# A change to a kernel

A Trainium2 kernel in Tile for eight cores. Each change is traced through the code before it is run; then its result is given, and at the end why.

## The inputs

From the reference program:

~~~python
kernel_name = 'mk_seq_postln_d1_jaxref_r8_859f54'
~~~

The reference program's inputs, by name, type and shape, before any split over the cores:

~~~text
L0_attn_x: bfloat16 [1, 2048, 128]
L0_attn_Wqkv: bfloat16 [1536, 128]
L0_attn_Wo: bfloat16 [128, 512]
L0_ffn_ln_g: bfloat16 [128]
L0_ffn_ln_b: bfloat16 [128]
L0_ffn_aw1: bfloat16 [128, 512]
L0_ffn_ab1: bfloat16 [512]
L0_ffn_aw2: bfloat16 [512, 128]
L0_ffn_ab2: bfloat16 [128]
L0_ffn_gate_w: bfloat16 [128, 6]
L0_ffn_gate_b: bfloat16 [6]
L0_ffn_ew1: bfloat16 [6, 128, 256]
L0_ffn_eb1: bfloat16 [6, 256]
L0_ffn_ew2: bfloat16 [6, 256, 128]
L0_ffn_eb2: bfloat16 [6, 128]
L0_ffn_gens: bfloat16 [4, 128, 128]
L0_ffn_gc_w: bfloat16 [256, 1]
L0_ffn_gc_b: bfloat16 [1]
~~~

## The kernel

This version passes the check below.

~~~python
import numpy as np
import ml_dtypes
from concourse import mybir
import concourse.bass as bass
from concourse.masks import make_identity
BF = mybir.dt.bfloat16
F32 = mybir.dt.float32
F32R = mybir.dt.float32r
I32 = mybir.dt.int32
U32 = mybir.dt.uint32
AF = mybir.ActivationFunctionType
OP = mybir.AluOpType
AX = mybir.AxisListType
ET = mybir.EngineType
T = 2048
D = 128
HD = 64
NEG = -1.0e30
EPS = 1e-5
SAFE = 70.0
LIM = 16.0 * SAFE
EPS2 = EPS * EPS / (1.0 + EPS)
KX = float(np.sqrt(128.0 / (1.0 + EPS)))
K1 = float(np.sqrt(128.0))
B_H = 0
B_AB = 2048
B_EX = 2200
B_EPS = 2976
B_G = 2980
B_W = 3008
CW = 648
def input_shard_spec():
    return {
        "L0_attn_Wqkv": (("core_a", "core_b", "hbm"), None),
        "L0_ffn_gens": (("core_a", "core_b"), None, None),
    }
def _tables():
    bf = ml_dtypes.bfloat16
    pos = np.arange(T, dtype=np.float32)[:, None]
    div = np.exp(np.arange(0, HD, 2, dtype=np.float32) * np.float32(-np.log(10000.0) / HD)).astype(np.float32)
    ang = (pos * div).astype(np.float32)
    pe = np.stack([np.sin(ang), np.cos(ang)], axis=-1).reshape(T, HD)
    pet = np.concatenate([pe.T, pe.T], axis=0)
    c = np.zeros((128, CW), np.float32)
    c[:, 0:128] = np.eye(128)
    s = np.arange(128)[:, None]
    t = np.arange(128)[None, :]
    c[:, 128:256] = np.where(t < s, 0.0, 1.0)
    c[:, 256:384] = np.eye(128) - 1.0 / 128.0
    c[:, 384:512] = np.where(t < s, NEG, 0.0)
    c[:64, 512:576] = 1.0
    c[64:, 576:640] = 1.0
    c[:, 640:648] = np.arange(8)[None, :]
    return np.concatenate([c, pet], axis=1).astype(bf)
def kernel(tc, ins, outs):
    nc = tc.nc
    P = 128
    x = ins["L0_attn_x"]
    out = outs[0]
    tab_d = nc.inline_tensor(_tables(), name="tab")
    pid = nc.sync.partition_id()
    groups = [list(range(8))]
    V = nc.vector
    stt = nc.vector.scalar_tensor_tensor
    mm = nc.tensor.matmul
    with (
        tc.sbuf_pool(name="sb", bufs=1) as sb,
        tc.sbuf_pool(name="wk", bufs=2) as wk,
        tc.sbuf_pool(name="pp", bufs=6) as ppool,
        tc.psum_pool(name="psS", bufs=2) as psS,
        tc.psum_pool(name="psO", bufs=2) as psO,
        tc.psum_pool(name="psM", bufs=2) as psM,
    ):
        with tc.manual_schedule(engines={ET.PE, ET.DVE, ET.Activation, ET.SP, ET.Pool}):
            wT = sb.tile([P, 320], BF, name="wT")
            xT = sb.tile([P, T], BF, name="xT")
            cst = sb.tile([P, CW + T], BF, name="cst")
            pet = cst[:, CW : CW + T]
            wq = sb.tile([96, 2, P], BF, name="wq")
            nc.sync.dma_start_transpose(out=xT[:, 0:512], in_=x[0, 0:512, :])
            nc.scalar.dma_start(out=wq[:], in_=ins["L0_attn_Wqkv"][:, :].rearrange("(n p) e -> p n e", p=96))
            nc.scalar.dma_start(out=pet[:, 0:512], in_=tab_d[:, CW : CW + 512])
            nc.sync.dma_start_transpose(out=xT[:, 512:1024], in_=x[0, 512:1024, :])
            nc.scalar.dma_start(out=pet[:, 512:1024], in_=tab_d[:, CW + 512 : CW + 1024])
            nc.sync.dma_start_transpose(out=xT[:, 1024:2048], in_=x[0, 1024:2048, :])
            nc.sync.dma_start(out=cst[:, 0:CW], in_=tab_d[:, 0:CW])
            nc.sync.dma_start(out=pet[:, 1024:2048], in_=tab_d[:, CW + 1024 : CW + 2048])
            nc.scalar.preload_act_table_set("exp_and_others")
            idt = sb.tile([P, P], BF, name="idt")
            make_identity(nc, idt[:])
            ident = idt[:]
            bz = sb.tile([P, B_W], BF, name="bz")
            nc.gpsimd.memset(bz[:], 0.0)
            nc.gpsimd.memset(bz[0:1, B_EPS : B_EPS + 1], float(np.sqrt(128.0 * EPS2)))
            nc.gpsimd.memset(bz[0:1, B_G : B_G + 8], NEG)
            spare = sb.tile([P, 12, 65], F32, name="spare")
            nc.gpsimd.memset(spare[:], 0.0)
            tri = cst[:, 128:256]
            cent = cst[:, 256:384]
            maskT = cst[:, 384:512]
            wz = sb.tile([P, 512], BF, name="wz")
            V.memset(wz[:], 0.0)
            selqk = sb.tile([P, P], BF, name="selqk")
            V.memset(selqk[:], 0.0)
            V.memset(selqk[0:64, 0:64], 1.0)
            V.memset(selqk[64:128, 64:128], 1.0)
            st_ = {}
            NSQ = 3
            def r32(name):
                return sb.tile([P, 256], F32R, name=name)
            gen = sb.tile([P, 256], BF, name="gen")
            nc.sync.dma_start(out=gen[:, 0:128], in_=ins["L0_ffn_gens"][0, :, :])
            nc.sync.dma_start_transpose(out=gen[:, 128:256], in_=ins["L0_ffn_gens"][0, :, :])
            B1 = r32("B1")
            nc.gpsimd.tensor_scalar(B1[:], gen[:], 1.0 / (1 << NSQ), None, OP.mult)
            idp = sb.tile([P, 256], F32, name="idp")
            nc.gpsimd.tensor_copy(idp[:, 0:128], ident)
            nc.gpsimd.tensor_copy(idp[:, 128:256], ident)
            BI = sb.tile([P, 256], F32, name="BI")
            nc.gpsimd.tensor_tensor(BI[:], B1[:], idp[:], OP.add)
            P1 = sb.tile([P, 256], F32, name="P1")
            nc.gpsimd.tensor_scalar(P1[:], B1[:], 0.25, None, OP.mult)
            nc.gpsimd.tensor_tensor(P1[:], P1[:], idp[:], OP.add)
            st_.update(B1=B1, BI=BI, P1=P1)
            a2T = sb.tile([P, 512], BF, name="a2T")
            nc.sync.dma_start_transpose(out=a2T[:], in_=ins["L0_ffn_aw2"][:, :])
            e2T = sb.tile([P, 1536], BF, name="e2T")
            e2v = ins["L0_ffn_ew2"][:, :, :].rearrange("e h d -> (e h) d")
            nc.sync.dma_start_transpose(out=e2T[:, 0:1024], in_=e2v[0:1024, :])
            nc.sync.dma_start_transpose(out=e2T[:, 1024:1536], in_=e2v[1024:1536, :])
            lsum = sb.tile([P, P], F32, name="lsum")
            V.memset(lsum[:], 0.0)
            V.memset(lsum[0:1, :], 1.0)
            V.memset(lsum[64:65, :], 1.0)
            ones = sb.tile([P, P], BF, name="ones")
            V.memset(ones[:], 1.0)
            va = sb.tile([P, 16, HD + 1], BF, name="va")
            V.memset(va[:, :, HD : HD + 1], 1.0)
            nhalf = sb.tile([P, 2], F32, name="nhalf")
            V.memset(nhalf[:], -0.5)
            sgn = sb.tile([P, 129], F32, name="sgn")
            V.memset(sgn[:, 0:128], -0.5)
            V.memset(sgn[:, 128:129], 0.5)
            u2 = [sb.tile([P, 129], F32, name=f"u2{h}") for h in range(2)]
            for h in range(2):
                nc.gpsimd.memset(u2[h][:, 128:129], float(np.sqrt(128.0 * EPS)))
            keep = sb.tile([P, 1], F32, name="keep")
            V.memset(keep[:], 1.0)
            pz = psM.tile([P, 512], F32, name="m")
            for _ in range(6):
                mm(pz[:], lhsT=wz[:, 0:128], rhs=wz[:], start=True, stop=True)
            pw = psS.tile([P, 2, 512], F32, name="s")[:, 0, :]
            for n in range(2):
                mm(pw[:, 96 * n : 96 * n + 96], lhsT=wq[:, n, :], rhs=ident[0:96, 0:96], start=True, stop=True)
            for _ in range(2):
                mm(pz[:], lhsT=wz[:, 0:128], rhs=wz[:], start=True, stop=True)
            V.tensor_copy(wT[:, 0:192], pw[:, 0:192])
            V.tensor_copy(wT[:, 192:256], wT[:, 64:128])
            V.tensor_copy(wT[:, 256:320], wT[:, 0:64])
            A = sb.tile([P, T], BF, name="A")
            B = sb.tile([P, T], BF, name="B")
            sq = sb.tile([P, T], BF, name="sq")
            nmx = sb.tile([P, 4], F32, name="nmx")
            run = sb.tile([P, 4], F32, name="run")
            sc = sb.tile([P, 3], F32, name="sc")
            flag = sb.tile([1, 1], I32, name="flag")
            pb_ = {}
            pa_ = {}
            def proj(c):
                cs = slice(512 * c, 512 * c + 512)
                a_ = psM.tile([P, 512], F32, name="m")[:]
                pa_[c] = a_
                mm(a_, lhsT=wT[:, 0:128], rhs=xT[:, cs], start=True, stop=False)
                mm(a_, lhsT=ident, rhs=pet[:, cs], start=False, stop=True)
            def projb(c):
                cs = slice(512 * c, 512 * c + 512)
                pb_[c] = psO.tile([P, 512], F32, name="o")
                mm(pb_[c][:], lhsT=wT[:, 192:320], rhs=xT[:, cs], start=True, stop=True)
            def aevac(c):
                cs = slice(512 * c, 512 * c + 512)
                if c < 2:
                    nc.scalar.activation(sq[:, cs], pa_[c], AF.Square)
                nc.scalar.activation(A[:, cs], pa_[c], AF.Identity)
            def badd(c):
                cs = slice(512 * c, 512 * c + 512)
                V.tensor_tensor(B[:, cs], pb_[c][:], pet[:, cs], OP.add)
            def swap(c):
                cs = slice(512 * c, 512 * c + 512)
                nc.sync.dma_start(out=B[0:64, cs], in_=A[64:128, cs])
                nc.sync.dma_start(out=B[64:128, cs], in_=A[0:64, cs])
            def square(c):
                cs = slice(512 * c, 512 * c + 512)
                V.tensor_tensor(sq[:, cs], A[:, cs], A[:, cs], OP.mult)
            pn_ = {}
            def bn(c):
                cs = slice(512 * c, 512 * c + 512)
                if c == 0:
                    pn = psS.tile([P, 2, 512], F32, name="s")[:, 0, :]
                else:
                    pn = psM.tile([P, 512], F32, name="m")[:]
                pn_[c] = pn
                mm(pn, lhsT=selqk[:], rhs=sq[:, cs], start=True, stop=True)
                V.tensor_reduce(nmx[:, c : c + 1], pn, AX.X, OP.max)
                if c > 0:
                    V.tensor_reduce(run[:, c : c + 1], nmx[:, 0 : c + 1], AX.X, OP.max)
            def bl(c):
                pn = pn_[c]
                src = nmx if c == 0 else run
                mm(pn[:, 0:1], lhsT=lsum[:], rhs=src[:, c : c + 1], start=True, stop=True)
                if c < 3:
                    V.tensor_scalar(sc[:, c : c + 1], pn[:, 0:1], LIM, 0.125, OP.is_le, OP.mult)
                else:
                    V.tensor_scalar(flag[:], pn[0:1, 0:1], LIM, None, OP.is_gt)
            pv_ = {}
            def v_mm(g):
                pv = psO.tile([P, 512], F32, name="o") if g == 0 else psM.tile([P, 512], F32, name="m")
                pv_[g] = pv
                for b in range(8):
                    bb = 8 * g + b
                    mm(pv[:, 64 * b : 64 * b + 64], lhsT=xT[:, 128 * bb : 128 * bb + 128], rhs=wT[:, 128:192], start=True, stop=True)
            def v_evac(g):
                src = pv_[g][:].rearrange("p (b d) -> p b d", d=64)
                dst = va[:, 8 * g : 8 * g + 8, 0:HD]
                V.tensor_copy(dst, src)
            an = [sb.tile([P, 8, HD], BF, name=f"an{h}") for h in range(2)]
            rcv = [sb.tile([P, 8, HD], BF, name=f"rcv{h}") for h in range(2)]
            def pieces_of(c):
                d = 4 * c
                r = [[(2 * p, 0, 0), (2 * p + 1, 0, 512)] for p in range(2 * c)]
                r.append([(d, 0, 0), (d + 1, 1, 512), (d + 3, 3, 896)])
                r.append([(d + 2, 2, 0)])
                return [(c, i, len(r), p) for i, p in enumerate(r)]
            po = {}
            stS = {}
            ptS = {}
            def qk(item):
                c, i, n_, piece = item
                s_ = psS.tile([P, 2, 512], F32, name="s")
                sf = s_[:].rearrange("p a b -> p (a b)")
                for (sbk, off, pos) in piece:
                    n = 512 - 128 * off
                    h = pos // 512
                    k_ = (B if h == 0 else A)[64 * h : 64 * h + 64, 128 * sbk : 128 * sbk + 128]
                    q_ = (A if h == 0 else B)[64 * h : 64 * h + 64, 512 * c + 128 * off : 512 * c + 512]
                    mm(sf[:, pos : pos + n], lhsT=k_, rhs=q_, start=(pos % 512 == 0), stop=True, skip_group_check=True)
                for (sbk, off, pos) in piece:
                    if sbk >= 4 * c:
                        mm(sf[:, pos : pos + 128], lhsT=ident, rhs=maskT, start=False, stop=True, skip_group_check=True)
                stS[(c, i)] = sf
            def ex(item):
                c, i, n_, piece = item
                tot = max(pos + 512 - 128 * off for (_, off, pos) in piece)
                pt = ppool.tile([P, 1024], BF, name="pt")
                scale = sc[:, c : c + 1] if c < 2 or (c == 2 and i < 3) else 0.125
                nc.scalar.activation(pt[:, 0:tot], stS[(c, i)][:, 0:tot], AF.Exp, scale=scale)
                ptS[(c, i)] = pt
            def pv(item):
                c, i, n_, piece = item
                if i == 0:
                    po[c] = [psO.tile([P, 512], F32, name="o") for _ in range(2)]
                pt = ptS[(c, i)]
                first = i == 0
                for (sbk, off, pos) in piece:
                    for tb in range(off, 4):
                        last = i == n_ - 1 and tb == 3
                        a = pos + 128 * (tb - off)
                        for h in range(2):
                            mm(
                                po[c][h][:, 65 * tb : 65 * tb + 65], lhsT=pt[64 * h : 64 * h + 64, a : a + 128],
                                rhs=va[64 * h : 64 * h + 64, sbk, :], start=first, stop=last, skip_group_check=True,
                            )
                        first = False
            def evac(c):
                p0, p1 = po[c]
                t1 = wk.tile([P, 260], F32, name="t1")
                if c < 1:
                    V.tensor_copy(t1[:], p1[:, 0:260])
                    V.tensor_tensor(t1[:], t1[:], p0[:, 0:260], OP.add)
                else:
                    stt(t1[:], p1[:, 0:260], keep[:], spare[:, 4 * c - 4 : 4 * c, :].rearrange("p a b -> p (a b)"), OP.mult, OP.add)
                    stt(t1[:], p0[:, 0:260], keep[:], t1[:], OP.mult, OP.add)
                tv = t1[:].rearrange("p (t d) -> p t d", d=65)
                rl = wk.tile([P, 4, 1], F32, name="rl")
                V.reciprocal(rl[:], tv[:, :, 64:65])
                V.tensor_tensor(an[c // 2][:, 4 * (c % 2) : 4 * (c % 2) + 4, :], tv[:, :, 0:64], rl[:].broadcast_to([P, 4, 64]), OP.mult)
            def exchange(h):
                with tc.collective(replica_groups=groups, shared_outs=[rcv[h][:]], sems=1) as cc:
                    (recv,) = cc.sems
                    cc.remote_dma_broadcast_einops(rcv[h][:], an[h][:], remote_sem=recv, rearrange="R p S f -> S p R f")
                    cc.wait_inc(recv, 16, acquire=[rcv[h][:]])
            lo, hi = slice(0, 128), slice(128, 256)
            def pair_mm(l0, r0, l1, r1):
                pe_ = psM.tile([P, 512], F32, name="m")
                mm(pe_[:, 0:128], lhsT=l0, rhs=r0, start=True, stop=True)
                mm(pe_[:, 128:256], lhsT=l1, rhs=r1, start=True, stop=True)
                return pe_[:, 0:256]
            def ex1():
                B1 = st_["B1"]
                B2 = r32("B2")
                V.tensor_copy(B2[:], pair_mm(B1[:, hi], B1[:, lo], B1[:, lo], B1[:, hi]))
                st_["B2"] = B2
            def ex2():
                B1, B2, BI, P1 = st_["B1"], st_["B2"], st_["BI"], st_["P1"]
                B3 = r32("B3")
                V.tensor_copy(B3[:], pair_mm(B2[:, hi], B1[:, lo], B2[:, lo], B1[:, hi]))
                Va = sb.tile([P, 256], F32, name="Va")
                stt(Va[:], B2[:], 1.0 / 20.0, P1[:], OP.mult, OP.add)
                Vt = r32("Vt")
                stt(Vt[:], B3[:], 1.0 / 120.0, Va[:], OP.mult, OP.add)
                st_.update(B3=B3, Vt=Vt)
            def ex3():
                B2, BI = st_["B2"], st_["BI"]
                W = sb.tile([P, 256], F32, name="W")
                stt(W[:], B2[:], 0.5, BI[:], OP.mult, OP.add)
                st_["W"] = W
            def ex4():
                B3, Vt, W = st_["B3"], st_["Vt"], st_["W"]
                X = r32("X0")
                stt(X[:], pair_mm(B3[:, hi], Vt[:, lo], Vt[:, lo], B3[:, hi]), 1.0 / 6.0, W[:], OP.mult, OP.add)
                st_["X"] = X
            def exsq(i):
                X = st_["X"]
                X2 = r32(f"X{i}")
                V.tensor_copy(X2[:], pair_mm(X[:, hi], X[:, lo], X[:, lo], X[:, hi]))
                st_["X"] = X2
            it = pieces_of(0) + pieces_of(1)
            it2 = pieces_of(2) + pieces_of(3)
            proj(0)
            aevac(0)
            projb(0)
            badd(0)
            proj(1)
            aevac(1)
            bn(0)
            projb(1)
            qk(it[0])
            bl(0)
            badd(1)
            proj(2)
            ex(it[0])
            aevac(2)
            swap(2)
            bn(1)
            qk(it[1])
            v_mm(0)
            ex(it[1])
            qk(it[2])
            bl(1)
            ex(it[2])
            proj(3)
            aevac(3)
            swap(3)
            square(2)
            v_evac(0)
            qk(it[3])
            ex(it[3])
            bn(2)
            pv(it[0])
            square(3)
            qk(it[4])
            ex(it[4])
            pv(it[1])
            bl(2)
            qk(it[5])
            evac(0)
            bn(3)
            ex1()
            ex(it[5])
            qk(it2[0])
            ex(it2[0])
            qk(it2[1])
            ex(it2[1])
            pv(it[2])
            pv(it[3])
            qk(it2[2])
            ex(it2[2])
            bl(3)
            pv(it[4])
            pv(it[5])
            wo = sb.tile([P, 512], BF, name="wo")
            nc.sync.dma_start(out=wo[:], in_=ins["L0_attn_Wo"][:, :])
            xTo = sb.tile([P, 2, P], BF, name="xTo")
            for h in range(2):
                nc.sync.dma_start(out=xTo[:, h, :], in_=xT[:, bass.ds(pid * 128 + h * 1024, 128)])
            rows = sb.tile([16, P], BF, name="rows")
            nc.sync.dma_start(out=rows[0:6, :], in_=ins["L0_ffn_eb2"][:, :])
            nc.sync.dma_start(out=rows[6:7, :], in_=ins["L0_ffn_ab2"][:].rearrange("(o f) -> o f", o=1))
            nc.sync.dma_start(out=rows[7:8, :], in_=ins["L0_ffn_ln_g"][:].rearrange("(o f) -> o f", o=1))
            nc.sync.dma_start(out=rows[8:9, :], in_=ins["L0_ffn_ln_b"][:].rearrange("(o f) -> o f", o=1))
            nc.sync.dma_start(out=rows[9:11, :], in_=ins["L0_ffn_gc_w"][:, :].rearrange("(o f) q -> o (f q)", o=2))
            aw1 = sb.tile([P, 512], BF, name="aw1")
            nc.sync.dma_start(out=aw1[:], in_=ins["L0_ffn_aw1"][:, :])
            ew1 = sb.tile([P, 6, 256], BF, name="ew1")
            nc.sync.dma_start(out=ew1[:], in_=ins["L0_ffn_ew1"][:, :, :].rearrange("e d h -> d e h"))
            gw = sb.tile([P, 8], BF, name="gw")
            V.memset(gw[:], 0.0)
            nc.sync.dma_start(out=gw[:, 0:6], in_=ins["L0_ffn_gate_w"][:, :])
            nc.sync.dma_start(out=bz[0:1, 0:512], in_=ins["L0_ffn_ab1"][:].rearrange("(o f) -> o f", o=1))
            nc.sync.dma_start(out=bz[0:1, 512:2048], in_=ins["L0_ffn_eb1"][:, :].rearrange("(o e) h -> o (e h)", o=1))
            nc.sync.dma_start(out=bz[0:1, B_G : B_G + 6], in_=ins["L0_ffn_gate_b"][:].rearrange("(o f) -> o f", o=1))
            gcb = sb.tile([1, 1], BF, name="gcb")
            nc.sync.dma_start(out=gcb[:], in_=ins["L0_ffn_gc_b"][:].rearrange("(o f) -> o f", o=1))
            rv = nc.values_load(flag[0:1, 0:1], engines=[ET.PE, ET.DVE, ET.Activation, ET.Pool, ET.SP])
            with tc.If(rv != 0):
                smt = sb.tile([P, T], F32, name="smt")
                nc.gpsimd.iota(smt[:], pattern=[[1, T]], base=0, channel_multiplier=-1, allow_small_or_imprecise_dtypes=True)
                res = sb.tile([P, 16, 65], F32, name="res")
                V.memset(res[:], 1.0)
                lim = sb.tile([P, 1], F32, name="lim")
                V.memset(lim[:], 0.0)
                qb = sb.tile([HD, P], BF, name="qb")
                sm = sb.tile([P, T], F32, name="sm")
                sx = sb.tile([P, T], BF, name="sx")
                pT = sb.tile([P, 16, P], BF, name="pT")
                sv = sb.tile([P, 8], F32, name="sv")
                with tc.For_i(0, 16, iteration_sync="reg_based") as b:
                    V.tensor_copy(qb[:], A[0:HD, bass.ds(b * 128, 128)])
                    V.tensor_scalar(sm[:], smt[:], lim[:], NEG, OP.is_gt, OP.mult)
                    for g in range(4):
                        sp_ = psM.tile([P, 512], F32, name="m")
                        mm(sp_[:], lhsT=qb[:], rhs=B[0:HD, 512 * g : 512 * g + 512], start=True, stop=True)
                        V.tensor_tensor(sm[:, 512 * g : 512 * g + 512], sm[:, 512 * g : 512 * g + 512], sp_[:], OP.add)
                    V.tensor_reduce(sv[:, 0:1], sm[:], AX.X, OP.max)
                    V.tensor_scalar(sv[:, 1:2], sv[:, 0:1], -0.125, None, OP.mult)
                    nc.scalar.activation(sx[:], sm[:], AF.Exp, bias=sv[:, 1:2], scale=0.125)
                    for g in range(4):
                        tp = psM.tile([P, 512], F32, name="m")
                        for j in range(4):
                            mm(tp[:, 128 * j : 128 * j + 128], lhsT=sx[:, 512 * g + 128 * j : 512 * g + 128 * j + 128], rhs=ident, start=True, stop=True)
                        V.tensor_copy(pT[:, 4 * g : 4 * g + 4, :].rearrange("p a b -> p (a b)"), tp[:])
                    ro = psM.tile([P, 512], F32, name="m")
                    for k in range(16):
                        mm(ro[:, 0:65], lhsT=pT[:, k, :], rhs=va[:, k, :], start=(k == 0), stop=(k == 15))
                    V.reciprocal(sv[:, 2:3], ro[:, 64:65])
                    V.tensor_scalar(res[:, bass.ds(b, 1), 0:64].rearrange("p o d -> p (o d)"), ro[:, 0:64], sv[:, 2:3], None, OP.mult)
                    V.tensor_scalar(lim[:], lim[:], 128.0, None, OP.add)
                V.tensor_copy(an[0][:, 0:4, :], res[:, 0:4, 0:64])
                V.tensor_copy(spare[:], res[:, 4:16, :])
                V.memset(keep[:], 0.0)
                nc.gpsimd.memset(A[0:64, 1536:2048], 0.0)
                nc.gpsimd.memset(B[64:128, 1536:2048], 0.0)
            qk(it2[3])
            ex(it2[3])
            evac(1)
            exchange(0)
            def prep_small():
                pc = psM.tile([P, 512], F32, name="m")
                mm(pc[:, 0:11], lhsT=rows[0:11, :], rhs=ident[0:11, 0:11], start=True, stop=True)
                colf = sb.tile([P, 16], F32, name="colf")
                V.tensor_copy(colf[:, 0:11], pc[:, 0:11])
                colb = sb.tile([P, 16], BF, name="colb")
                V.tensor_copy(colb[:, 0:11], pc[:, 0:11])
                gk = sb.tile([P, 1], F32, name="gk")
                V.tensor_scalar(gk[:], pc[:, 7:8], KX, None, OP.mult)
                ca = sb.tile([P, 130], BF, name="ca")
                nc.gpsimd.tensor_copy(ca[:, 0:128], cent)
                nc.gpsimd.tensor_copy(ca[:, 128:129], colb[:, 9:10])
                cb = sb.tile([P, 130], F32R, name="cb")
                nc.gpsimd.tensor_copy(cb[:, 0:128], cent)
                nc.gpsimd.tensor_copy(cb[:, 128:129], colf[:, 10:11])
                nc.gpsimd.tensor_copy(cb[:, 129:130], colf[:, 10:11])
                iota = sb.tile([P, 8], F32, name="iota")
                nc.gpsimd.tensor_copy(iota[:], cst[:, 640:648])
                st_.update(colf=colf, colb=colb, gk=gk, ca=ca, cb=cb, iota=iota)
            woT = sb.tile([P, 4, P], BF, name="woT")
            def prep_wo():
                ps = psM.tile([P, 512], F32, name="m")
                for j in range(4):
                    mm(ps[:, 128 * j : 128 * j + 128], lhsT=wo[:, 128 * j : 128 * j + 128], rhs=cent, start=True, stop=True)
                V.tensor_copy(woT[:].rearrange("p a b -> p (a b)"), ps[:])
            eall = sb.tile([P, 8, 256], BF, name="eall")
            def exlast():
                X = st_["X"]
                eb = sb.tile([P, 256], BF, name="eb")
                V.tensor_copy(eb[:], pair_mm(X[:, hi], X[:, lo], X[:, lo], X[:, hi]))
                with tc.collective(replica_groups=groups, shared_outs=[eall[:]], sems=1) as cc:
                    (recv,) = cc.sems
                    cc.remote_dma_broadcast_einops(eall[:], eb[:], remote_sem=recv, repeat="R p f -> S p R f")
                    cc.wait_inc(recv, 16, acquire=[eall[:]])
            RC = sb.tile([P, 129], BF, name="RC")
            def exR1():
                E = [eall[:, 2 * i, 0:128] for i in range(4)]
                ETr = [eall[:, 2 * i, 128:256] for i in range(4)]
                pr1 = psM.tile([P, 512], F32, name="m")
                mm(pr1[:, 0:128], lhsT=ETr[2], rhs=E[3], start=True, stop=True)
                mm(pr1[:, 128:256], lhsT=E[1], rhs=ETr[0], start=True, stop=True)
                r1 = r32("r1")
                V.tensor_copy(r1[:], pr1[:, 0:256])
                st_["r1"] = r1
            def exR2():
                r1 = st_["r1"]
                pr2 = psM.tile([P, 512], F32, name="m")
                mm(pr2[:, 0:128], lhsT=r1[:, 0:128], rhs=r1[:, 128:256], start=True, stop=True)
                RT = sb.tile([P, 128], F32R, name="RT")
                V.tensor_copy(RT[:], pr2[:, 0:128])
                st_["RT"] = RT
            def exR3():
                pr3 = psM.tile([P, 512], F32, name="m")
                mm(pr3[:, 0:130], lhsT=st_["RT"][:], rhs=st_["cb"][:], start=True, stop=True)
                V.tensor_scalar(RC[:], pr3[:, 0:129], 0.25, None, OP.mult)
            w2 = sb.tile([P, 16, 129], BF, name="w2")
            def prep_a2(g):
                ps = psM.tile([P, 512], F32, name="m")
                for j in range(2):
                    k = 2 * g + j
                    mm(ps[:, 129 * j : 129 * j + 129], lhsT=a2T[:, 128 * k : 128 * k + 128], rhs=st_["ca"][:, 0:129], start=True, stop=True)
                if g == 1:
                    mm(ps[0:1, 260:389], lhsT=st_["colb"][:, 6:7], rhs=st_["ca"][:, 0:129], start=True, stop=True)
                V.tensor_copy(w2[:, 2 * g : 2 * g + 2, :].rearrange("p a b -> p (a b)"), ps[:, 0:258])
                if g == 1:
                    V.tensor_copy(bz[0:1, B_AB : B_AB + 128], ps[0:1, 260:388])
                    V.tensor_tensor(bz[0:1, B_AB + 128 : B_AB + 129], ps[0:1, 388:389], gcb[:], OP.add)
            def prep_e2(g):
                ps = (psM if g % 2 else psO).tile([P, 512], F32, name="m" if g % 2 else "o")
                for j in range(3):
                    k = 3 * g + j
                    mm(ps[:, 129 * j : 129 * j + 129], lhsT=e2T[:, 128 * k : 128 * k + 128], rhs=RC[:], start=True, stop=True)
                dst = w2[:, 4 + 3 * g : 7 + 3 * g, :].rearrange("p a b -> p (a b)")
                if g < 2:
                    nc.scalar.activation(dst, ps[:, 0:387], AF.Identity)
                else:
                    V.tensor_copy(dst, ps[:, 0:387])
            er = sb.tile([6, 129], BF, name="er")
            sel = sb.tile([6, 6, P], BF, name="sel")
            nc.gpsimd.tensor_copy(sel[:], idt[0:6, 0:6].rearrange("p (e o) -> p e o", o=1).broadcast_to([6, 6, P]))
            def prep_eb():
                ps = psM.tile([P, 512], F32, name="m")
                mm(ps[0:6, 0:129], lhsT=st_["colb"][:, 0:6], rhs=RC[:], start=True, stop=True)
                V.tensor_copy(er[:], ps[0:6, 0:129])
            pre_ = {}
            def pre(h):
                if h == 0:
                    pa = psM.tile([P, 512], F32, name="m")[:]
                    qa = [pa[:, 0:256], pa[:, 256:512]]
                else:
                    tt_ = psS.tile([P, 2, 512], F32, name="s")
                    py = tt_[:, 1, :]
                    qa = [tt_[:, 0, 0:256], tt_[:, 1, 256:512]]
                def resid():
                    mm(py[:, 128:129], lhsT=ones[:], rhs=bz[:, B_EPS : B_EPS + 1], start=True, stop=False, skip_group_check=True)
                    mm(py[:, 0:128], lhsT=xTo[:, h, :], rhs=cent, start=False, stop=False, skip_group_check=True)
                if h == 1:
                    resid()
                rv_ = rcv[h][:].rearrange("p r f -> p (r f)")
                for j in range(4):
                    mm(qa[j // 2][:, 128 * (j % 2) : 128 * (j % 2) + 128], lhsT=rv_[:, 128 * j : 128 * j + 128], rhs=ident,
                       start=(h == 0 or j < 2), stop=True, skip_group_check=True)
                aT = wk.tile([P, 4, P], BF, name="aT")
                if h == 0:
                    V.tensor_copy(aT[:].rearrange("p a b -> p (a b)"), pa)
                else:
                    V.tensor_copy(aT[:, 0:2, :].rearrange("p a b -> p (a b)"), qa[0])
                    nc.scalar.activation(aT[:, 2:4, :].rearrange("p a b -> p (a b)"), qa[1], AF.Identity)
                yield
                if h == 0:
                    py = psM.tile([P, 512], F32, name="m")[:]
                    resid()
                for j in range(4):
                    mm(py[:, 0:128], lhsT=aT[:, j, :], rhs=woT[:, j, :], start=False, stop=(j == 3), skip_group_check=True)
                ss = wk.tile([P, 4], F32, name="ss")
                jk = wk.tile([P, 129], F32, name="jk")
                if h == 0:
                    yb = sb.tile([P, 129], F32, name="yb")
                    V.tensor_copy(yb[:], py[:, 0:129])
                    py = yb[:]
                    stt(jk[:], py, 1.0, py, OP.mult, OP.mult, accum_out=ss[:, 0:1])
                else:
                    nc.scalar.activation(jk[:], py[:, 0:129], AF.Square, accum_out=ss[:, 0:1])
                nc.gpsimd.tensor_tensor(ss[:, 1:2], ss[:, 0:1], nhalf[:, 0:1], OP.pow)
                nc.gpsimd.tensor_scalar(ss[:, 2:3], ss[:, 0:1], 128.0 * (EPS - EPS2), None, OP.add)
                nc.gpsimd.tensor_tensor(ss[:, 3:4], ss[:, 2:3], nhalf[:, 0:1], OP.pow)
                yield
                xh = wk.tile([P, P], BF, name="xh")
                V.tensor_scalar(xh[:], py[:, 0:128], ss[:, 1:2], None, OP.mult)
                yield
                px = psM.tile([P, 512], F32, name="m")[:, 0:128] if h == 0 else qa[0][:, 0:128]
                mm(px, lhsT=xh[:], rhs=ident, start=True, stop=True, skip_group_check=True)
                xnT = wk.tile([P, P], BF, name="xnT")
                V.tensor_scalar(xnT[:], px, st_["gk"][:], st_["colf"][:, 8:9], OP.mult, OP.add)
                x1 = wk.tile([P, P], F32, name="x1")
                V.tensor_scalar(x1[:], py[:, 0:128], ss[:, 3:4], 2.0 * K1, OP.mult, OP.mult)
                pre_[h] = (x1, xnT)
            ob = [sb.tile([P, P], BF, name=f"ob{h}") for h in range(2)]
            oall = [sb.tile([P, 8, P], BF, name=f"oall{h}") for h in range(2)]
            pab_ = {}
            hid_ = {}
            ph_ = {}
            def ffn_fill(h, g):
                ph = psS.tile([P, 2, 512], F32, name="s")
                for b in range(2):
                    for j in range(4):
                        k = 8 * g + 4 * b + j
                        mm(ph[:, b, 128 * j : 128 * j + 128], lhsT=bz[:, 128 * k : 128 * k + 128], rhs=ones[:], start=(j == 0), stop=False, skip_group_check=True)
                ph_[(h, g)] = ph
            def ffn_gate0(h):
                pab = psM.tile([P, 512], F32, name="m")
                pab_[h] = pab
                mm(pab[:, 0:129], lhsT=ones[:], rhs=bz[:, B_AB : B_AB + 129], start=True, stop=False, skip_group_check=True)
            pg_ = {}
            def ffn_gate1(h):
                pg = psM.tile([P, 512], F32, name="m")
                pg_[h] = pg
                mm(pg[:, 0:8], lhsT=ones[:], rhs=bz[:, B_G : B_G + 8], start=True, stop=False, skip_group_check=True)
                mm(pg[:, 0:8], lhsT=pre_[h][1][:], rhs=gw[:], start=False, stop=True, skip_group_check=True)
            def ffn_hid(h, g):
                xnT = pre_[h][1]
                if g == 0:
                    hid_[h] = wk.tile([P, 16, P], BF, name="hid")
                ph = ph_[(h, g)]
                for b in range(2):
                    for j in range(4):
                        k = 8 * g + 4 * b + j
                        if k < 4:
                            w_ = aw1[:, 128 * k : 128 * k + 128]
                        else:
                            w_ = ew1[:, (k - 4) // 2, 128 * ((k - 4) % 2) : 128 * ((k - 4) % 2) + 128]
                        mm(ph[:, b, 128 * j : 128 * j + 128], lhsT=w_, rhs=xnT[:], start=False, stop=(j == 3), skip_group_check=True)
                nc.scalar.activation(hid_[h][:, 8 * g : 8 * g + 8, :].rearrange("p a b -> p (a b)"), ph[:].rearrange("p a b -> p (a b)"), AF.Gelu)
            gt_ = {}
            def ffn_gate2(h):
                lg = wk.tile([P, 8], F32, name="lg")
                V.tensor_copy(lg[:], pg_[h][:, 0:8])
                m8 = wk.tile([P, 8], F32, name="m8")
                V.max(m8[:], lg[:])
                df = wk.tile([P, 1], F32, name="df")
                V.tensor_tensor(df[:], m8[:, 1:2], m8[:, 0:1], OP.subtract)
                ix = wk.tile([P, 8], U32, name="ix")
                V.max_index(ix[:], m8[:], lg[:])
                ixf = wk.tile([P, 2], F32, name="ixf")
                V.tensor_copy(ixf[:], ix[:, 0:2])
                tA = wk.tile([P, 8], F32, name="tA")
                V.tensor_scalar(tA[:], st_["iota"][:], ixf[:, 0:1], None, OP.is_equal)
                sA = wk.tile([P, 8], F32, name="sA")
                stt(sA[:], st_["iota"][:], ixf[:, 1:2], tA[:], OP.is_equal, OP.add)
                dA = wk.tile([P, 8], F32, name="dA")
                stt(dA[:], st_["iota"][:], ixf[:, 1:2], tA[:], OP.is_equal, OP.subtract)
                gt_[h] = (df, sA, dA)
            def ffn_gate3(h):
                df, sA, dA = gt_[h]
                th = wk.tile([P, 1], F32, name="th")
                nc.scalar.activation(th[:], df[:], AF.Tanh, scale=0.5)
                wv = wk.tile([P, 8], F32, name="wv")
                stt(wv[:], dA[:], th[:], sA[:], OP.mult, OP.add)
                gt_[h] = wv
            acc_ = {}
            ua_ = {}
            def ffn_abel(h):
                pab = pab_[h]
                for j in range(4):
                    mm(pab[:, 0:129], lhsT=hid_[h][:, j, :], rhs=w2[:, j, :], start=False, stop=(j == 3), skip_group_check=True)
                acc = wk.tile([P, 129], F32, name="acc")
                V.tensor_tensor(acc[:], pab[:, 0:129], sgn[:], OP.mult)
                ua = wk.tile([P, P], F32, name="ua")
                V.tensor_tensor(ua[:], pre_[h][0][:], pab[:, 0:128], OP.add)
                acc_[h] = acc
                ua_[h] = ua
            pex_ = {}
            def ffn_ebias(h, g):
                pe_ = psO.tile([P, 512], F32, name="o")
                pex_[(h, g)] = pe_
                for j in range(2):
                    mm(pe_[:, 129 * j : 129 * j + 129], lhsT=sel[:, 2 * g + j, :], rhs=er[:], start=(j == 0), stop=False, skip_group_check=True)
            def ffn_exp(h, g):
                pe_ = pex_[(h, g)]
                for j in range(2):
                    e = 2 * g + j
                    for k in range(2):
                        mm(pe_[:, 129 * j : 129 * j + 129], lhsT=hid_[h][:, 4 + 2 * e + k, :], rhs=w2[:, 4 + 2 * e + k, :], start=False, stop=(k == 1), skip_group_check=True)
                for j in range(2):
                    e = 2 * g + j
                    a2 = wk.tile([P, 129], F32, name="acc")
                    stt(a2[:], pe_[:, 129 * j : 129 * j + 129], gt_[h][:, e : e + 1], acc_[h][:], OP.mult, OP.add)
                    acc_[h] = a2
            def ffn_out(h):
                acc, ua = acc_[h], ua_[h]
                zt = wk.tile([P, 1], F32, name="zt")
                nc.scalar.activation(zt[:], acc[:, 128:129], AF.Tanh)
                V.tensor_tensor(ua[:], ua[:], acc[:, 0:128], OP.add)
                stt(u2[h][:, 0:128], acc[:, 0:128], zt[:], ua[:], OP.mult, OP.add)
                s2 = wk.tile([P, 2], F32, name="s2")
                jk = wk.tile([P, 129], F32, name="jk")
                stt(jk[:], u2[h][:], 1.0, u2[h][:], OP.mult, OP.mult, accum_out=s2[:, 0:1])
                nc.gpsimd.tensor_tensor(s2[:, 1:2], s2[:, 0:1], nhalf[:, 0:1], OP.pow)
                V.tensor_scalar(ob[h][:], u2[h][:, 0:128], s2[:, 1:2], K1, OP.mult, OP.mult)
            def gather(h):
                with tc.collective(replica_groups=groups, shared_outs=[oall[h][:]], sems=1) as cc:
                    (recv,) = cc.sems
                    cc.remote_dma_broadcast_einops(oall[h][:], ob[h][:], remote_sem=recv, repeat="R p f -> S p R f")
                    cc.wait_inc(recv, 16, acquire=[oall[h][:]])
                nc.sync.dma_start(out=out[0, 1024 * h : 1024 * h + 1024, :].rearrange("(r p) e -> p r e", p=P), in_=oall[h][:])
            pg0 = pre(0)
            nx = lambda g: next(g, None)
            q_ = lambda k: (qk(it2[k]), ex(it2[k]))
            v_ = lambda k: pv(it2[k])
            ex2()
            q_(4)
            v_mm(1)
            v_evac(1)
            v_(0)
            q_(5)
            v_(1)
            ex3()
            prep_wo()
            v_(2)
            q_(6)
            v_(3)
            ex4()
            q_(7)
            prep_small()
            v_(4)
            v_(5)
            q_(8)
            exsq(1)
            evac(2)
            prep_a2(0)
            q_(9)
            exsq(2)
            v_(6)
            v_(7)
            q_(10)
            nx(pg0)
            v_(8)
            q_(11)
            exlast()
            v_(9)
            q_(12)
            nx(pg0)
            v_(10)
            q_(13)
            nx(pg0)
            v_(11)
            prep_a2(1)
            ffn_fill(0, 0)
            nx(pg0)
            v_(12)
            v_(13)
            exR1()
            evac(3)
            exchange(1)
            exR2()
            exR3()
            ffn_gate1(0)
            warm = wk.tile([P, 1], F32, name="warm")
            nc.scalar.activation(warm[:], keep[:], AF.Gelu)
            ffn_hid(0, 0)
            prep_e2(2)
            prep_eb()
            prep_e2(3)
            ffn_fill(0, 1)
            ffn_hid(0, 1)
            ffn_gate2(0)
            ffn_gate3(0)
            prep_e2(0)
            prep_e2(1)
            ffn_gate0(0)
            ffn_abel(0)
            pg1 = pre(1)
            nx(pg1)
            ffn_ebias(0, 0)
            ffn_ebias(0, 1)
            nx(pg1)
            ffn_exp(0, 0)
            ffn_gate0(1)
            ffn_fill(1, 0)
            nx(pg1)
            ffn_exp(0, 1)
            nx(pg1)
            ffn_gate1(1)
            ffn_hid(1, 0)
            ffn_fill(1, 1)
            ffn_hid(1, 1)
            ffn_gate2(1)
            ffn_ebias(0, 2)
            ffn_exp(0, 2)
            ffn_gate3(1)
            ffn_out(0)
            gather(0)
            ffn_abel(1)
            ffn_ebias(1, 0)
            ffn_ebias(1, 1)
            ffn_exp(1, 0)
            ffn_exp(1, 1)
            ffn_ebias(1, 2)
            ffn_exp(1, 2)
            ffn_out(1)
            gather(1)
~~~

## The check

Each version is built for the chip and then run in the instruction-level simulator with its race detector on. The run must end, and the outputs must be finite and agree with the reference within bounds. A version can fail by a data race, a semaphore race, a deadlock, NaN or inf, wrong values, a read of memory that it has not written, or a refusal by the build. The simulator fills memory that was never written with NaN and refuses most reads of bytes that still belong to an earlier tile. Tile gives a tile its slot at its first write; tiles of one tag take their slots in the order in which the code first writes them, while other ready work may be reordered; a deadlock over slots is found when the kernel is built.

## Change 1, to the kernel above

~~~diff
--- before.py
+++ after.py
@@ -571,12 +571,18 @@
                 nc.gpsimd.tensor_tensor(ss[:, 3:4], ss[:, 2:3], nhalf[:, 0:1], OP.pow)
                 yield
                 xh = wk.tile([P, P], BF, name="xh")
-                V.tensor_scalar(xh[:], py[:, 0:128], ss[:, 1:2], None, OP.mult)
+                if h == 0:
+                    V.tensor_scalar(xh[:], py[:, 0:128], ss[:, 1:2], None, OP.mult)
+                else:
+                    nc.scalar.activation(xh[:], py[:, 0:128], AF.Identity, scale=ss[:, 1:2])
                 yield
                 px = psM.tile([P, 512], F32, name="m")[:, 0:128] if h == 0 else qa[0][:, 0:128]
                 mm(px, lhsT=xh[:], rhs=ident, start=True, stop=True, skip_group_check=True)
                 xnT = wk.tile([P, P], BF, name="xnT")
-                V.tensor_scalar(xnT[:], px, st_["gk"][:], st_["colf"][:, 8:9], OP.mult, OP.add)
+                if h == 0:
+                    V.tensor_scalar(xnT[:], px, st_["gk"][:], st_["colf"][:, 8:9], OP.mult, OP.add)
+                else:
+                    nc.scalar.activation(xnT[:], px, AF.Identity, scale=st_["gk"][:], bias=st_["colf"][:, 8:9])
                 x1 = wk.tile([P, P], F32, name="x1")
                 V.tensor_scalar(x1[:], py[:, 0:128], ss[:, 3:4], 2.0 * K1, OP.mult, OP.mult)
                 pre_[h] = (x1, xnT)
@@ -626,6 +632,7 @@
                 V.tensor_tensor(df[:], m8[:, 1:2], m8[:, 0:1], OP.subtract)
                 ix = wk.tile([P, 8], U32, name="ix")
                 V.max_index(ix[:], m8[:], lg[:])
+                yield
                 ixf = wk.tile([P, 2], F32, name="ixf")
                 V.tensor_copy(ixf[:], ix[:, 0:2])
                 tA = wk.tile([P, 8], F32, name="tA")
@@ -635,6 +642,7 @@
                 dA = wk.tile([P, 8], F32, name="dA")
                 stt(dA[:], st_["iota"][:], ixf[:, 1:2], tA[:], OP.is_equal, OP.subtract)
                 gt_[h] = (df, sA, dA)
+                yield
             def ffn_gate3(h):
                 df, sA, dA = gt_[h]
                 th = wk.tile([P, 1], F32, name="th")
@@ -648,11 +656,11 @@
                 pab = pab_[h]
                 for j in range(4):
                     mm(pab[:, 0:129], lhsT=hid_[h][:, j, :], rhs=w2[:, j, :], start=False, stop=(j == 3), skip_group_check=True)
-                acc = wk.tile([P, 129], F32, name="acc")
+                acc = wk.tile([P, 129], F32, name="acc0")
                 V.tensor_tensor(acc[:], pab[:, 0:129], sgn[:], OP.mult)
                 ua = wk.tile([P, P], F32, name="ua")
                 V.tensor_tensor(ua[:], pre_[h][0][:], pab[:, 0:128], OP.add)
-                acc_[h] = acc
+                acc_[(h, 0)] = acc
                 ua_[h] = ua
             pex_ = {}
             def ffn_ebias(h, g):
@@ -668,8 +676,16 @@
                         mm(pe_[:, 129 * j : 129 * j + 129], lhsT=hid_[h][:, 4 + 2 * e + k, :], rhs=w2[:, 4 + 2 * e + k, :], start=False, stop=(k == 1), skip_group_check=True)
                 for j in range(2):
                     e = 2 * g + j
-                    a2 = wk.tile([P, 129], F32, name="acc")
-                    stt(a2[:], pe_[:, 129 * j : 129 * j + 129], gt_[h][:, e : e + 1], acc_[h][:], OP.mult, OP.add)
+                    a2 = wk.tile([P, 129], F32, name=f"acc{j}")
+                    src = pe_[:, 129 * j : 129 * j + 129]
+                    if e == 1:
+                        V.tensor_scalar(a2[:], src, gt_[h][:, e : e + 1], None, OP.mult)
+                    else:
+                        stt(a2[:], src, gt_[h][:, e : e + 1], acc_[(h, j)][:], OP.mult, OP.add)
+                    acc_[(h, j)] = a2
+                if g == 2:
+                    a2 = wk.tile([P, 129], F32, name="accs")
+                    V.tensor_tensor(a2[:], acc_[(h, 0)][:], acc_[(h, 1)][:], OP.add)
                     acc_[h] = a2
             def ffn_out(h):
                 acc, ua = acc_[h], ua_[h]
@@ -714,64 +730,68 @@
             evac(2)
             prep_a2(0)
             q_(9)
-            exsq(2)
+            nx(pg0)
+            q_(10)
             v_(6)
             v_(7)
-            q_(10)
+            exsq(2)
+            q_(11)
+            v_(8)
             nx(pg0)
-            v_(8)
-            q_(11)
+            q_(12)
+            v_(9)
             exlast()
-            v_(9)
-            q_(12)
-            nx(pg0)
             v_(10)
             q_(13)
             nx(pg0)
             v_(11)
             prep_a2(1)
             ffn_fill(0, 0)
-            nx(pg0)
             v_(12)
             v_(13)
-            exR1()
+            nx(pg0)
             evac(3)
             exchange(1)
-            exR2()
-            exR3()
             ffn_gate1(0)
             warm = wk.tile([P, 1], F32, name="warm")
             nc.scalar.activation(warm[:], keep[:], AF.Gelu)
+            g20 = ffn_gate2(0)
+            g21 = ffn_gate2(1)
             ffn_hid(0, 0)
+            ffn_fill(0, 1)
+            ffn_hid(0, 1)
+            exR1()
+            nx(g20)
+            exR2()
+            exR3()
+            nx(g20)
+            ffn_gate3(0)
             prep_e2(2)
             prep_eb()
+            pg1 = pre(1)
+            nx(pg1)
+            prep_e2(0)
             prep_e2(3)
-            ffn_fill(0, 1)
-            ffn_hid(0, 1)
-            ffn_gate2(0)
-            ffn_gate3(0)
-            prep_e2(0)
-            prep_e2(1)
             ffn_gate0(0)
             ffn_abel(0)
-            pg1 = pre(1)
+            prep_e2(1)
             nx(pg1)
             ffn_ebias(0, 0)
             ffn_ebias(0, 1)
+            ffn_exp(0, 0)
             nx(pg1)
-            ffn_exp(0, 0)
             ffn_gate0(1)
+            nx(pg1)
             ffn_fill(1, 0)
-            nx(pg1)
-            ffn_exp(0, 1)
-            nx(pg1)
+            ffn_hid(1, 0)
             ffn_gate1(1)
-            ffn_hid(1, 0)
             ffn_fill(1, 1)
             ffn_hid(1, 1)
-            ffn_gate2(1)
+            ffn_exp(0, 1)
             ffn_ebias(0, 2)
+            nx(g21)
             ffn_exp(0, 2)
+            nx(g21)
             ffn_gate3(1)
             ffn_out(0)
             gather(0)
~~~

### Trace

1. The hunks in order:
   - In `pre`, for `h == 1`, `xh` and `xnT` move from DVE to ACT. They touch the `psS` tile `tt_`, `ss`, `gk` and `colf`.
   - `ffn_gate2` gains two `yield`s and becomes a generator.
   - `ffn_abel` renames tag `acc` to `acc0`, and its key becomes `(h, 0)`.
   - `ffn_exp` keeps two chains under `acc0` and `acc1`, summed at `g == 2` into `accs`.
   - The call list is reordered: `pg0` steps, `exsq(2)`, `exlast`, `exR*`, `prep_e2`, `ffn_fill(0, 1)`, `pg1` steps, and `g20`/`g21`.

2. ACT operands. The new line is `nc.scalar.activation(xh[:], py[:, 0:128], AF.Identity, scale=ss[:, 1:2])`. Input is PSUM, output is bf16 SBUF, and scale is a `[128,1]` fp32 column. The Trainium skill's ScalarE page gives `func(scale * in + bias)`, with scale and bias as immediates or per-partition pointers. So `scale=gk, bias=colf[:, 8:9]` equals the old mult then add. `ss[:, 1:2]` is written by the Pool `pow` in the preceding segment, and `gk` and `colf` by `prep_small`, called long before. The operands are legal and written.

3. Does ACT now collide with DVE in a bank? For `h == 1`, `py = tt_[:, 1, :]` is the second bank of `tt_`. `xh` on ACT reads it, and `x1` on DVE reads it too without needing `xh`. The Trainium skill's PSUM page says ACT and DVE reads of one bank and quadrant collide. Both are accesses to the one tile `tt_`, and no manual critical section encloses them. Tile serializes a same-bank pair of two engines within one tensor, so an edge exists. `px` is `qa[0][:, 0:128]`, in the first bank. PE writes it after `xh`, and ACT reads it through a tracked dependency. The earlier reader of that bank, the DVE copy to `aT[:, 0:2, :]`, is tracked against the PE write. No unordered pair remains.

4. Generator counts. `pre` has three yields, hence four segments. `nx(pg0)` stands after `q_(9)`, after `v_(8)`, after `q_(13)` and after `v_(13)`: four. `pre_[0]` therefore exists before `ffn_gate1(0)` and `ffn_hid(0, 0)`. `nx(pg1)` stands after `prep_eb()`, after `prep_e2(1)`, after `ffn_exp(0, 0)` and after `ffn_gate0(1)`: four, before `ffn_hid(1, 0)` and `ffn_gate1(1)`. `g20` is advanced twice. The second advance runs to `gt_[h] = (df, sA, dA)` ahead of `ffn_gate3(0)`. `g21` is likewise advanced twice before `ffn_gate3(1)`. Every body runs in full.

5. Accumulators, `h = 0`:
   - `ffn_abel` writes `acc0` tile 1.
   - `e = 0` writes `acc0` tile 2, reading tile 1.
   - `e = 1` takes `if e == 1` and writes `acc1` tile 1 with no earlier read, so the missing `(0, 1)` key is never looked up.
   - `e = 2` writes `acc0` tile 3 into the slot of tile 1, whose reader is done, while reading tile 2.
   - `e = 3` writes `acc1` tile 2.
   - `e = 4` and `e = 5` follow, then `accs` is the sum under `acc_[0]`.

   `ffn_out` reads `acc_[h]`, a key distinct from `(h, 0)`. The sum is the same up to rounding. `ffn_abel(1)` starts after `ffn_exp(0, 2)`, so two slots per tag suffice. Growth is four slots, each for a tile of 516 bytes; the listed tiles are far below the limit.

6. Could `pt` run out at six buffers? After `v_(5)` and `q_(8)`, items 6, 7 and 8 are live. `q_(9)` and `q_(10)` make five. `v_(6)` and `v_(7)` leave three, `q_(11)` makes four, `v_(8)` then `q_(12)` again four, and `v_(9)`, `v_(10)`, `q_(13)` leave 11 to 13. The maximum from there on is five.

7. `psM`, two slots. `pa`, `exsq(2)`, `py`, `exlast`, `prep_a2(1)` and `px` are each evacuated within their own call; for `h == 0`, `py` is copied to `yb`. Then `pg(0)` is held and `pr1` takes the other slot. The DVE order is the copy to `r1`, then `lg` at `nx(g20)`, which frees `pg(0)`. `pr2` takes `pr1`'s slot and `pr3` takes that of `pg(0)`. `prep_eb` and `prep_e2(3)` follow, and `pab(0)` is freed by `ffn_abel(0)`. `prep_e2(1)` is freed by ACT. `pab(1)` and `pg(1)` then hold both slots, and no further `m` tile is written before the end. No cycle arises.

8. `psS`, two slots. `ffn_fill(0, 0)` and `ffn_fill(0, 1)` are read by the two Gelus. `tt_` needs the slot of `ph(0, 0)`, freed by the first Gelu, which is issued earlier. `ffn_fill(1, 0)` takes the slot of `ph(0, 1)`, freed by the second Gelu. `ffn_fill(1, 1)` needs `tt_` released; its last readers, `xnT` and `x1`, are issued in the fourth `pg1` segment, before it. This closes.

9. `psO`, two slots. `po[3]` is released by `evac(3)`. `prep_e2(2)` is evacuated by DVE and `prep_e2(0)` by ACT. `ffn_ebias(0, 0)` and `(0, 1)` take their slots. `ffn_ebias(0, 2)` needs the slot of `(0, 0)`, freed in `ffn_exp(0, 0)`. The `h = 1` tiles follow the same rotation.

10. Data order of moved reads:
    - `prep_e2(2)` needs `RC`, written in `exR3()` before it.
    - `ffn_exp(0, 0)` reads `w2` blocks 4 to 7. `prep_e2(0)` writes 4 to 6 and `prep_e2(1)` writes 7 to 9, both earlier. Blocks 10 to 15 come from calls 2 and 3.
    - `er` is written in `prep_eb()` before `ffn_ebias(0, 0)`.
    - `B_AB` is written in `prep_a2(1)` before `ffn_gate0(0)`.
    - `exsq(1)`, `exsq(2)`, `exlast` stay in order, so the squaring count is unchanged.

    All reads have earlier writers.

11. Cross-core waits. The collectives keep the order `exchange(0)`, `exlast`, `exchange(1)`, `gather(0)`, `gather(1)`. `rcv[0]` is first read after `exchange(0)`. `eall` is read in `exR1()`, now after `exchange(1)`, with `acquire=[eall[:]]` covering it. `rcv[1]` is read by `pg1` after `exchange(1)`. No send depends on a read that comes later on a peer.

12. Cross-engine check at `pg1`. ACT runs both Gelus, the gate Tanh, the `aT` half, `prep_e2(0)`, `prep_e2(1)`, Square, `xh`, `xnT`, then the next Gelu. `xnT` waits for PE's `px`, which follows `ffn_exp(0, 0)` and `ffn_gate0(1)` on PE. Those need only earlier results. There is no loop.

13. Forecast: no fault is found. The riskiest new access is the ACT read of `py` beside the DVE read for `x1`, closed by Tile's same-bank serialization within `tt_`. The run is expected to end with right values.

Verdict before the run: it passes the check (chance of passing: 88 in 100).

### Result

The version passed the check.

## Why change 1 passed

A near version deadlocked:

~~~text
concourse.bass_interp.DeadlockException: Deadlock detected!
Tile m_995 (needed by I-996, InstMatmult from kernel.py::493) is waiting for a slot of tag 'm' (without tag= or offset=, a tile's tag is its name) of pool 'psM' (bufs=2); all of that tag's slots are held by m_955, m_993.
If the tiles on a line above must be live at the same time, raise bufs= for their tag or give some of them another tag.
Core 0, ins I-998, InstTensorCopy from kernel.py::495 deadlocked waiting for instruction I-996, InstMatmult from kernel.py::493 to complete in instruction I-998
[cut]
~~~

From that version to this one:

~~~diff
--- before.py
+++ after.py
@@ -762,7 +762,6 @@
             ffn_hid(0, 1)
             exR1()
-            ffn_gate0(0)
+            nx(g20)
             exR2()
-            nx(g20)
             exR3()
             nx(g20)
@@ -774,4 +773,5 @@
             prep_e2(0)
             prep_e2(3)
+            ffn_gate0(0)
             ffn_abel(0)
             prep_e2(1)
~~~

The place most exposed is tag `m` of `psM`, which has two slots. `ffn_gate1(0)` takes one for `pg_[0]`, and the only read that lets it go is `V.tensor_copy(lg[:], pg_[h][:, 0:8])` in the first segment of `ffn_gate2(0)`.

The passing version calls `nx(g20)` between `exR1()` and `exR2()`. On DVE the `r1` copy and then the `lg` copy come ahead of the `RT` copy, so both slots can be free when `pr2` is first written. `ffn_gate0(0)`, whose tile is held until `ffn_abel(0)`, comes only after `prep_e2(3)`.

The near version put `ffn_gate0(0)` straight after `exR1()` and the first `nx(g20)` after `exR2()`. `pab_[0]` then took the slot that `pr1` gave up, while `pg_[0]` still held the other. The `RT` copy waited for the `pr2` matmul, and the `lg` copy that would free `pg_[0]` stood behind it on DVE.

The message fits: `m_995` waits, `m_955` and `m_993` hold, and `I-998`, an `InstTensorCopy`, waits on `I-996`, an `InstMatmult`. Likely these are `pr2`, `pg_[0]`, `pab_[0]` and the `RT` copy. The rule, two slots each released only after the last access to its tile, comes from the code and the message.

On a chip. No chip run of this version is shown, and a pass in the simulator leaves that open.

The trace in hindsight. The forecast was right, and step 7 decided it: it recorded that the `lg` copy at `nx(g20)`, next on DVE after the copy to `r1`, frees `pg(0)`, and that `pab(0)` is freed by `ffn_abel(0)`. The near version breaks exactly that order.

Recounted: four advances each for `pg0` and `pg1`, two each for `g20` and `g21`, at most five live `pt` tiles in the reordered region, four added slots, each for a tile of 516 bytes.

The pass settles, for the simulator, the two-chain sum and the ACT read of `py` beside the DVE read. Step 5 gave no SBUF total; the successful build settles that the kernel fits.

To carry over. When a reordering moves calls that take tiles of a two-slot PSUM tag, list which tiles are held at each new first write. Then check that the read freeing a slot is not queued, on its in-order engine, behind an instruction that needs that write.
